# A change to a kernel

A Trainium2 kernel in raw Bass. Each change is traced through the code before it is run; then its result is given, and at the end why.

## The inputs

The reference program's inputs, by name, type and shape:

~~~text
x: float32 [32, 128, 128]
ctx_1024: float32 [32, 128, 128]
L0_xattn_Wq: float32 [128, 128]
L0_xattn_Wk: float32 [128, 128]
L0_xattn_Wv: float32 [128, 128]
L0_xattn_Wo: float32 [128, 128]
L0_ffn_norm_weight: float32 [128]
L0_ffn_router_w: float32 [8, 128]
L0_ffn_sw1: float32 [128, 512]
L0_ffn_sb1: float32 [512]
L0_ffn_sw2: float32 [512, 128]
L0_ffn_sb2: float32 [128]
L0_ffn_ew1: float32 [8, 128, 512]
L0_ffn_eb1: float32 [8, 512]
L0_ffn_ew2: float32 [8, 512, 128]
L0_ffn_eb2: float32 [8, 128]
L1_xattn_w_q: float32 [128, 128]
L1_xattn_w_k: float32 [128, 128]
L1_xattn_w_v: float32 [128, 128]
L1_xattn_w_o: float32 [128, 128]
L1_ffn_Wg: float32 [8, 128]
L1_ffn_ln_scale: float32 [8, 128]
L1_ffn_ln_bias: float32 [8, 128]
L1_ffn_W1: float32 [8, 128, 32]
L1_ffn_b1: float32 [8, 32]
L1_ffn_W2: float32 [8, 32, 128]
L1_ffn_b2: float32 [8, 128]
~~~

## The kernel

This version passes the check below. Parts that the changes do not touch are left out, as marked.

~~~python
from contextlib import ExitStack
import numpy as np
import concourse.bass as bass
from concourse import mybir
P = 128
B = 32
H, D = 16, 8
BLK = 8
GB = 4
G = B // GB
GT = GB * P
E0, HID = 8, 512
# ... lines 13 to 15 left out
SLOTS = 3
# ... lines 17 to 19 left out
Q_TERMS = (0, 0, 0, 1, 1, 2)
K_TERMS = (0, 1, 2, 0, 1, 0)
STACK_ROWS = 16 * len(Q_TERMS)
# ... lines 23 to 33 left out
EPS_LN, EPS_RMS, EPS_TOP = 1e-5, 1e-8, 1e-6
# ... lines 35 to 41 left out
def wait(eng, sem, value):
    if not (isinstance(value, int) and value <= 0):
        eng.wait_ge(sem, value)
# ... lines 45 to 54 left out
class Kernel:
# ... lines 56 to 59 left out
    def sb(self, name, shape, dtype=F32):
        return self.ctx.enter_context(self.nc.sbuf_tensor(name, shape, dtype))
    def sem(self, name):
        self.open_sems.append(self.nc.alloc_semaphore(name=name))
        return self.open_sems[-1]
# ... lines 65 to 71 left out
        for sem, value in counts:
            wait(eng, sem, value)
    def sems(self, prefix, names):
        return {n: self.sem(f"{prefix}_{n}") for n in names.split()}
# ... lines 76 to 91 left out
            self.head_rows = self.sb("head_rows", [P, 2, BLK, P], BF16)
# ... lines 93 to 99 left out
            self.half = self.sb("half", [P, 8])
            self.zero = self.sb("zero", [P, 1])
# ... lines 102 to 109 left out
    def consts(self):
        nc = self.nc
        done = self.const_done = nc.alloc_semaphore(name="const_done")
        ii = self.sb("iota_int", [P, 8], mybir.dt.int32)
        with nc.Block() as block:
            @block.gpsimd
            def _(pool):
# ... lines 117 to 122 left out
                nc.gpsimd.tensor_copy(self.ident16[:], self.ident[:]).then_inc(done, 1)
                nc.gpsimd.tensor_copy(self.iota8[:], ii[:]).then_inc(done, 1)
                nc.gpsimd.memset(self.half[:], -0.5).then_inc(done, 1)
                nc.gpsimd.memset(self.zero[:], 0.0).then_inc(done, 1)
                nc.gpsimd.memset(self.zeros[:], 0.0).then_inc(done, 1)
                nc.gpsimd.memset(self.slots[:], 0).then_inc(done, 1)
    def make_head_rows(self, pool, done, part):
        nc = self.nc
        if part == 0:
            nc.gpsimd.memset(self.head_rows[:], 0.0).then_inc(done, 1)
        pool.wait_ge(done, 1 + part)
        nc.gpsimd.affine_select(out=self.head_rows[:], in_=self.head_rows[:], compare_op=ALU.not_equal, fill=1.0,
                                base=-STACK_ROWS - BLK * part, pattern=[[-2 * BLK, 2], [-1, BLK], [0, P]],
                                channel_multiplier=1).then_inc(done, 1)
    def transpose_in(self, pe, bank, src, **kw):
        for j in range(GB):
            last = self.nc.tensor.transpose(self.psum[:, bank, j * P:(j + 1) * P], src[:, j * P:(j + 1) * P],
                                            self.ident[:])
        return last
# ... lines 142 to 157 stand in the diff
            v_all = sb("v", [P, B, P])
# ... lines 159 to 168 stand in the diff
            v_st = sb("v_st", [P, 2, 2 * V_HALF])
            v_par = v_st[:].rearrange("p r (n x) -> p r n x", n=2)[:, :, :, 0:BLK * V_COLS]
            v_heads = v_par.rearrange("p r n (m c) -> p r n m c", c=V_COLS)
            u = sb("u", [P, 2, P])
            rden = sb("rden", [P, BLK, 2])
# ... lines 174 to 176 left out
            t2 = [sb(f"t2_{n}", [P, GT]) for n in "qk"] if rope else None
            rot = [sb(f"rot_{n}", [P, GT]) for n in "qk"] if rope else None
            rest = [sb(f"rest_{n}", [P, GT]) for n in "qk"]
            w_q, w_qs, w_k, w_ks, w_v, w_o = (self.attn_w[:, n] for n in range(6))
            weights = ((w_q, w_qs), (w_k, w_ks))
# ... lines 182 to 192 stand in the diff
            y_heads = y[:].rearrange("p (n m d) -> p m n d", n=2, m=BLK)
            qk = "qk"
            def four(ap):
                return ap.rearrange("p (b t) -> p b t", b=GB)
            def at(t, offset, first=0):
                g, j = (t - offset) // GB + 2, (t - offset) % GB
                return g if j == first and 0 <= g < G else None
            def ring(g):
                return g % SLOTS, g // SLOTS + 1
            with nc.Block() as block:
                @block.sync
                def _(sp):
                    def load_c(g):
                        wait(sp, s["c_tr"], g - 1)
                        sp.dma_start(four(self.c_in[:, g % 2]), self.ins["ctx"][:, bass.ts(g, GB)],
                                     ).then_inc(c_in[g % 2], 16)
                    if l == 0:
                        sp.dma_start(self.x[:, 0:GB], self.ins["x"][:, 0:GB]).then_inc(x_in[0], 16)
                    load_c(0)
                    sp.dma_start(self.attn_w[:], self.ins[f"attn_w{l}"]).then_inc(s["w_in"], 16)
                    if rope:
                        sp.dma_start(self.rope_t[:], self.ins["rope"]).then_inc(s["w_in"], 16)
                    load_c(1)
                    if l == 0:
                        for g in range(1, G):
                            sp.dma_start(self.x[:, bass.ts(g, GB)], self.ins["x"][:, bass.ts(g, GB)],
                                         ).then_inc(x_in[g], 16)
                    def stack(g, w, part):
# ... lines 221 to 227 stand in the diff
                                continue
                            src = parts[w][:, g % 2, part]
                            if w == 0:
                                sp.dma_start(q_stack[16 * t:16 * t + 16, slot], src).then_inc(stacked[slot], 16)
                            else:
                                for par in range(2):
                                    r0 = 16 * t + 8 * par
                                    sp.dma_start(k_stack[r0:r0 + 8, par, slot], src[64 * par:64 * par + 64],
                                                 ).then_inc(stacked[slot], 16)
# ... lines 237 to 243 left out
                def _(pool):
# ... lines 245 to 247 left out
                    nc.gpsimd.memset(nm_cols[:], 0.0).then_inc(s["nm_zero"], 1)
                    nc.gpsimd.memset(v_st[:], 0.0).then_inc(s["v_zero"], 1)
                    pool.wait_ge(s["v_zero"], 1)
                    pool.wait_ge(s["nm_zero"], 1)
                    for r in range(2):
                        nc.gpsimd.memset(v_heads[:, r, :, :, D:D + 1], 1.0).then_inc(s["v_st"], 1)
                    def gather(b):
                        wait(pool, s["routed"], b - YG + 1)
                        for n in range(2):
                            pool.indirect_dma_start(yg[:, b % YG, n], None, self.ys[:],
# ... lines 258 to 268 stand in the diff
                        pool.wait_ge(s["t2_" + n], g + 1)
                        nc.gpsimd.tensor_tensor(rot[w][:], rot[w][:], t2[w][:], ALU.add).then_inc(s["rot_" + n], 1)
                    def remainder(w, g):
                        n = qk[w]
                        pool.wait_ge(s["high_" + n], g + 1)
                        wait(pool, s["low_" + n], g)
                        nc.gpsimd.tensor_tensor(rest[w][:], rot[w][:], parts[w][:, g % 2, 0], ALU.subtract,
                                                ).then_inc(s["rest_" + n], 1)
                    def low(w, g):
                        n = qk[w]
                        pool.wait_ge(s["mid_" + n], g + 1)
                        nc.gpsimd.tensor_tensor(parts[w][:, g % 2, 2], rest[w][:], parts[w][:, g % 2, 1], ALU.subtract,
                                                ).then_inc(s["low_" + n], 1)
                    def values(b):
                        pool.wait_ge(s["v_out"], b // GB + 1)
                        if b == 0:
                            pool.wait_ge(s["v_st"], 2)
                        wait(pool, s["pv"], 2 * (b - 1))
                        nc.gpsimd.tensor_copy(v_heads[:, b % 2, :, :, 0:D],
                                              v_all[:, b].rearrange("p (n m d) -> p n m d", n=2, d=D),
                                              ).then_inc(s["v_st"], 1)
                    def split(b):
                        r = b % 2
                        pool.wait_ge(s["negmax"], 4 * b + 4)
                        wait(pool, s["nm_tr"], b - 1)
                        nc.gpsimd.tensor_copy(nm_parts[:, r, :, 0], negmax[:, r]).then_inc(s["split_high"], 1)
# ... lines 295 to 345 stand in the diff
                        act.wait_ge(s["rest_" + n], g + 1)
                        nc.scalar.activation(parts[w][:, g % 2, 1], rest[w][:], ACT.Copy).then_inc(s["mid_" + n], 1)
                    def exp(unit, b):
                        n = 2 * b + unit
# ... lines 350 to 356 stand in the diff
                        wait(act, s["u_tr"], b)
                        nc.scalar.activation(u[:].rearrange("p a t -> p (a t)"), ps[:, PV_BANK, 0:2 * P], ACT.Copy,
                                             ).then_inc(s["u_out"], 1)
                    def copy_nm(b):
                        act.wait_ge(s["nm_tr"], b + 1)
                        wait(act, s["p2"], 2 * (b - SLOTS * GB) + 2)
                        rows = q_stack[STACK_ROWS:P, b // GB % SLOTS].rearrange(
                            "p (b j t) -> p b j t", b=BLK, j=GB)[:, :, b % GB]
                        nc.scalar.activation(rows, nm_psum[STACK_ROWS:P].unsqueeze(1).to_broadcast(
                            [MAX_ROWS, BLK, P]), ACT.Copy).then_inc(s["nm_out"], 1)
                    def copy_yT(b):
# ... lines 368 to 401 stand in the diff
                        if l == 0 and t >= 0 and t % GB == 1 and t < B:
                            rows = self.xs[:].rearrange("(c p) d -> p c d", p=P)
                            act.dma_start(rows[:, bass.ts(t // GB, n)], self.zeros[:].unsqueeze(1).to_broadcast([P, n, P]),
# ... lines 405 to 413 stand in the diff
                            rows = k_stack[STACK_ROWS:P, par, slot].rearrange("p (b j t) -> p b j t", b=BLK, j=GB)
                            nc.vector.tensor_copy(rows, self.head_rows[STACK_ROWS:P, par].unsqueeze(2).to_broadcast(
                                [P - STACK_ROWS, BLK, GB, P])).then_inc(s["zeroed"], 1)
                    def routed(b):
                        dve.wait_ge(gathered[b % YG], 32 * (b // YG + 1))
                        nc.vector.scalar_tensor_tensor(self.x[:, b], yg[:, b % YG, 0], self.gates[:, b, 0:1],
                                                       self.x[:, b], ALU.mult, ALU.add).then_inc(s["routed0"], 1)
                    def routed_second(b):
# ... lines 422 to 473 stand in the diff
                            wait(dve, s["split"], b - 1)
                        nc.vector.tensor_reduce(negmax[:, b % 2, :, 2 * unit:2 * unit + 2].rearrange("p n b -> p b n"),
                                                ps[:, P1_BANK + unit % 2].rearrange("p (b n t) -> p b n t", b=2, n=2),
                                                AX, ALU.max, negate=True).then_inc(s["negmax"], 1)
                    def add_x(b):
                        dve.wait_ge(s["o_mm"], b + 1)
                        nc.vector.tensor_tensor(self.x[:, b], ps[:, TAIL_BANK, 2 * P:3 * P], self.x[:, b], ALU.add,
                                                ).then_inc(s["x_add"], 1)
                    def normalise(b):
                        dve.wait_ge(s["u_tr"], b + 1)
                        nc.vector.reciprocal(rden[:], sums[:, :, :, D]).then_inc(s["den"], 1)
                        dve.wait_ge(s["den"], b + 1)
                        wait(dve, s["y_tr"], b)
# ... lines 487 to 563 stand in the diff
                        c0 = blk * GT + b % GB * P
                        return q_stack[0:rows, b // GB % SLOTS, c0:c0 + P]
                    def k_cols(b, blk, rows, par):
                        c0 = blk * GT + b % GB * P
                        return k_stack[0:rows, par, b // GB % SLOTS, c0:c0 + P]
                    def p1(b, unit):
                        wait(pe, s["negmax"], 4 * b + unit - 1)
                        for j in range(2):
                            blk = 2 * unit + j
                            last = nc.tensor.matmul(ps[:, P1_BANK + unit % 2, 2 * j * P:2 * (j + 1) * P],
                                                    q_cols(b, blk, STACK_ROWS), k_cols(b, blk, STACK_ROWS, slice(0, 2)),
                                                    start=True, stop=True)
# ... lines 576 to 586 stand in the diff
                        if half == 0:
                            pe.wait_ge(s["v_st"], b + 3)
                            wait(pe, s["u_out"], b)
                            if b + 1 < B:
                                pe.wait_ge(s["nm_out"], b + 2)
                        pe.wait_ge(s["exps"], 2 * b + half + 1)
# ... lines 593 to 598 left out
                        last.then_inc(s["pv"], 1)
                    def transpose_nm(b):
                        pe.wait_ge(s["split"], b + 1)
                        wait(pe, s["u_out"], b - 1)
                        nc.tensor.transpose(nm_psum, nm_cols[:, b % 2], self.ident16[:]).then_inc(s["nm_tr"], 1)
                    def output(b):
                        pe.wait_ge(s["yT"], b + 1)
                        nc.tensor.matmul(ps[:, TAIL_BANK, 2 * P:3 * P], yT[:], w_o, start=True, stop=True
                                         ).then_inc(s["o_mm"], 1)
                    def transpose_u(b):
                        pe.wait_ge(s["u_out"], b + 1)
                        wait(pe, s["x_add"], b)
                        for n in range(2):
                            last = nc.tensor.transpose(ps[:, TAIL_BANK, bass.ts(n, P)], u[:, n], self.ident[:])
                        last.then_inc(s["u_tr"], 1)
                    def transpose_y(b):
                        pe.wait_ge(s["y"], b + 1)
# ... lines 616 to 663 stand in the diff
                        if 0 <= t - 3 < B:
                            transpose_y(t - 3)
    def ffn0(self):
        nc, ps = self.nc, self.psum
        s = self.sems("f0", """small_in b2_rows sel tri iota b1_tr b2_tr b1_out b2_out b_hi b_rest b_mid b_low rows_zero
# ... lines 669 to 672 left out
        chunk_in = [self.sem(f"f0_chunk_in{r}") for r in range(CHUNKS_IN)]
        stored = [self.sem(f"f0_stored{r}") for r in range(CHUNKS_OUT)]
        experts_in = [self.sem(f"f0_experts_in{r}") for r in range(2)]
        UP_BANK, OUT_BANK, T_BANK, MISC_BANK, PFX_BANK = 0, 4, 5, 6, 7
        U_BANKS, H_BANKS, X_BANKS, A_BANKS = (0, 1), (2, 3), (5, 6), (4, 7)
# ... lines 678 to 680 left out
        xn = self.x_norm
        xT, outT = self.temp[:, 0:2], self.temp[:, 2]
        with ExitStack() as local:
            def sb(name, shape, dtype=F32):
                return local.enter_context(nc.sbuf_tensor(f"f0_{name}", shape, dtype))
# ... lines 686 to 698 left out
            bn = sb("bn", [P, 2, GB, 6])
            mv = sb("mv", [P, B, 2])
            veps = sb("veps", [P, B])
# ... lines 702 to 721 left out
            after = sb("after", [1, NSLOT, E0 - 1], BF16)
            blockf = sb("blockf", [1, NSLOT])
            block_of = sb("block_of", [1, NSLOT], U32)
            w_in = sb("w_in", [P, 2, 2, HID])
# ... lines 726 to 745 left out
            with nc.Block() as block:
# ... lines 747 to 827 left out
                def _(act):
# ... lines 829 to 846 left out
                    def high(g, hb):
                        act.wait_ge(s["relu"], HB * g + hb + 1)
                        wait(act, s["down"], HB * (g - 1) + hb + 1)
                        nc.scalar.activation(h_hi[:, hb], hid[:, hb], ACT.Copy).then_inc(s["h_hi"], 1)
# ... lines 851 to 904 left out
                def _(dve):
                    def statistics(g):
                        for j in range(GB):
                            last = nc.vector.bn_stats(bn[:, g % 2, j], self.x[:, GB * g + j])
                        last.then_inc(s["stats"], 1)
                        dve.wait_ge(s["stats"], g + 1)
                        for j in range(GB):
                            last = nc.vector.bn_aggr(mv[:, GB * g + j], bn[:, g % 2, j])
                        last.then_inc(s["mv"], 1)
                    def norm(g):
# ... lines 915 to 1020 left out
                        nc.vector.tensor_copy(self.slots[:], slotf[:]).then_inc(s["slot"], 1)
# ... lines 1022 to 1085 left out
                def _(pe):
# ... lines 1087 to 1163 left out
                    def block_up(k):
                        e = experts[k] = pe.value_load(block_of[0:1, k:k + 1], min_val=0, max_val=E0 - 1)
                        bank = ps[:, U_BANKS[k % 2]]
# ... lines 1167 to 1181 left out
                    def block_down(k):
                        e = experts.pop(k)
                        bank = ps[:, A_BANKS[k % 2]]
# ... lines 1185 to 1210 left out
    def ffn1(self):
        nc, ps = self.nc, self.psum
# ... lines 1213 to 1219 left out
        with ExitStack() as local:
            def sb(name, shape, dtype=F32):
                return local.enter_context(nc.sbuf_tensor(f"f1_{name}", shape, dtype))
# ... lines 1223 to 1233 left out
            bn = sb("bn", [P, 2, GB, 6])
            mv = sb("mv", [P, 2, GB, 2])
            veps = sb("veps", [P, 2, GB])
            rstd = sb("rstd", [P, 2, GB])
# ... lines 1238 to 1248 left out
            with nc.Block() as block:
# ... lines 1250 to 1306 left out
                def _(dve):
                    def statistics(g, which, src, stats, mvs, ready):
# ... lines 1309 to 1315 left out
                    def norm(g, which, src, dst, mvs, ready, read, done):
# ... lines 1317 to 1498 left out
~~~

## The check

Each version is built for the chip and then run in the instruction-level simulator with its race detector on. The run must end, and the outputs must be finite and agree with the reference within bounds. A version can fail by a data race, a semaphore race, a deadlock, NaN or inf, wrong values, a read of memory that it has not written, or a refusal by the build. The simulator fills memory that was never written with NaN and refuses most reads of bytes that still belong to an earlier tile.

## Change 1, to the kernel above

~~~diff
--- before.py
+++ after.py
@@ -142,16 +142,21 @@
     def attention(self, l):
         nc, ps = self.nc, self.psum
         rope = l == 0
-        s = self.sems(f"a{l}", """w_in stats mv veps rstd xn xn_tr c_tr xT cT mm_q mms_q mm_k mms_k v_mm
+        s = self.sems(f"a{l}", """w_in stats mv veps rstd xn xn_tr c_tr xT cT mm_q mm_k v_mm
             t1_q t2_q rot_q t1_k t2_k rot_k high_q high_k rest_q rest_k mid_q mid_k low_q low_k v_out
-            slot_ready zeroed head_rows p1 negmax nm_zero split_high split nm_tr nm_out
+            zeroed head_rows p1 negmax nm_zero split_high split nm_tr nm_out
             p2 exps v_zero v_st pv u_out u_tr den y y_tr yT o_mm x_add routed0 routed""")
         x_in = [self.sem(f"a{l}_x_in{g}") for g in range(G)]
         c_in = [self.sem(f"a{l}_c_in{r}") for r in range(2)]
         stacked = [self.sem(f"a{l}_stacked{r}") for r in range(SLOTS)]
         gathered = [self.sem(f"a{l}_gathered{r}") for r in range(YG)]
-        X_AT, V_AT, K_AT, Q_AT = (0, 3, 1, 2) if rope else (2, 1, 1, 3)
-        FIRST = -14
+        cleared = [self.sem(f"a{l}_cleared{r}") for r in range(SLOTS)]
+        C_AT, V_AT, K_AT, Q_AT, X_AT = (-4, -1, -2, 0, -2) if rope else (-4, -1, -3, 2, 1)
+        STAT_AT, NORM_AT = (-9, -4) if rope else (-6, -1)
+        HIGH_AT = (2, 2) if rope else (0, 0)
+        MID_AT = (3, 3) if rope else (1, 3)
+        GATHER = 16
+        FIRST = -17
         with ExitStack() as local:
             def sb(name, shape, dtype=F32):
                 return local.enter_context(nc.sbuf_tensor(f"a{l}_{name}", shape, dtype))
@@ -159,10 +164,10 @@
             parts = [sb(f"{n}_parts", [P, 2, 3, GT], BF16) for n in "qk"]
             q_stack = sb("q_stack", [P, SLOTS, BLK * GT], BF16)
             k_stack = sb("k_stack", [P, 2, SLOTS, BLK * GT], BF16)
-            bn = sb("bn", [P, GB, 6])
-            mv = sb("mv", [P, GB, 2])
-            veps = sb("veps", [P, GB])
-            rstd = sb("rstd", [P, GB])
+            bn = sb("bn", [P, 2, GB, 6])
+            mv = sb("mv", [P, 2, GB, 2])
+            veps = sb("veps", [P, 2, GB])
+            rstd = sb("rstd", [P, 2, GB])
             negmax = sb("negmax", [P, 2, 2, BLK])
             nm_cols = sb("nm_cols", [P, 2, P], BF16)
             nm_parts = nm_cols[:, :, STACK_ROWS:P].rearrange("p r (a n b) -> p r a n b", a=2, n=2)
@@ -182,11 +187,7 @@
             cos4 = self.rope_t[:, 0:1].to_broadcast([P, GB, P])
             sin4 = self.rope_t[:, 1:2].to_broadcast([P, GB, P])
             pt = self.temp[:].rearrange("p (r a) n -> p r (a n)", r=2).rearrange("p r (a b t) -> p r a b t", a=2, b=4)
-            P1_BANK, P2_BANK, PV_BANK, TAIL_BANK = 0, 2, 6, 7
-            A_BANK, B_BANK = 0, 1
-            K_BANK, KS_BANK = (A_BANK, B_BANK) if rope else (B_BANK, None)
-            Q_BANK, QS_BANK = (A_BANK, B_BANK) if rope else (B_BANK, None)
-            X_BANK = B_BANK if rope else A_BANK
+            P1_BANK, P2_BANK, A_BANK, B_BANK, PV_BANK, TAIL_BANK = 0, 2, 4, 5, 6, 7
             nm_psum = ps[:, PV_BANK].bitcast(BF16)[:, 4 * P:5 * P]
             sums = ps[:, TAIL_BANK, 0:2 * P].rearrange("p (m c) -> p m c", c=32)[:, :, 0:V_COLS].rearrange(
                 "p m (n d) -> p m n d", n=2)
@@ -221,7 +222,7 @@
                         slot = g % SLOTS
                         sp.wait_ge(s[("high_", "mid_", "low_")[part] + qk[w]], g + 1)
                         if part == 0 and w == 1:
-                            sp.wait_ge(s["slot_ready"], min(g, SLOTS - 1) + 1)
+                            sp.wait_ge(cleared[slot], 1)
                             wait(sp, s["p2"], 2 * GB * (g - SLOTS + 1))
                         for t in range(len(Q_TERMS)):
                             if (Q_TERMS, K_TERMS)[w][t] != part:
@@ -258,11 +259,11 @@
                                                     bass.IndirectOffsetOnAxis(self.slots[:, b, n:n + 1], 0),
                                                     ).then_inc(gathered[b % YG], 16)
                     def inverse_std(g):
-                        pool.wait_ge(s["mv"], 2 * g + 2)
-                        nc.gpsimd.tensor_scalar(veps[:], mv[:, :, 1], EPS_LN, None, ALU.add).then_inc(s["veps"], 1)
+                        pool.wait_ge(s["mv"], GB * (g + 1))
+                        nc.gpsimd.tensor_scalar(veps[:, g % 2], mv[:, g % 2, :, 1], EPS_LN, None, ALU.add).then_inc(s["veps"], 1)
                         pool.wait_ge(s["veps"], g + 1)
-                        wait(pool, s["xn"], 2 * g)
-                        nc.gpsimd.tensor_tensor(rstd[:], veps[:], self.half[:, 0:GB], ALU.pow).then_inc(s["rstd"], 1)
+                        wait(pool, s["xn"], 2 * (g - 1))
+                        nc.gpsimd.tensor_tensor(rstd[:, g % 2], veps[:, g % 2], self.half[:, 0:GB], ALU.pow).then_inc(s["rstd"], 1)
                     def rotate(w, g):
                         n = qk[w]
                         pool.wait_ge(s["t1_" + n], g + 1)
@@ -295,51 +296,47 @@
                         pool.wait_ge(s["split_high"], b + 1)
                         nc.gpsimd.tensor_tensor(nm_parts[:, r, :, 1], negmax[:, r], nm_parts[:, r, :, 0],
                                                 ALU.subtract).then_inc(s["split"], 1)
-                    for t in range(FIRST, B + 1):
+                    for t in range(FIRST, B + 2):
                         if 0 <= t - 1 < B:
-                            values(t - 1)
-                        g = at(t, X_AT - 3)
+                            split(t - 1)
+                        if 0 <= t - 2 < B:
+                            values(t - 2)
+                        for w, offset in ((1, K_AT), (0, Q_AT)):
+                            g = at(t, offset + 1)
+                            if rope and g is not None:
+                                rotate(w, g)
+                            g = at(t, offset + HIGH_AT[w])
+                            if rope and g is not None:
+                                remainder(w, g)
+                            g = at(t, offset + MID_AT[w])
+                            if g is not None:
+                                low(w, g)
+                        g = at(t, STAT_AT + 3)
                         if g is not None:
                             inverse_std(g)
-                        if rope:
-                            for w, offset in ((0, Q_AT), (1, K_AT)):
-                                g = at(t, offset)
-                                if g is not None:
-                                    rotate(w, g)
-                        if rope:
-                            for w, offset in ((1, K_AT + 1), (0, Q_AT + 1)):
-                                g = at(t, offset)
-                                if g is not None:
-                                    remainder(w, g)
-                        for w, offset in ((0, Q_AT + (2 if rope else 1)), (1, K_AT + (2 if rope else 1))):
-                            g = at(t, offset)
-                            if g is not None:
-                                low(w, g)
-                        if l == 1 and 0 <= t + 14 < B:
-                            gather(t + 14)
-                        if 0 <= t < B:
-                            split(t)
+                        if l == 1 and 0 <= t + GATHER < B:
+                            gather(t + GATHER)
                 @block.scalar
                 def _(act):
                     def copy_c(g):
                         act.wait_ge(s["c_tr"], g + 1)
                         wait(act, s["v_mm"], g - 1)
-                        wait(act, s["mms_k" if rope else "mm_k"], g - 1)
-                        nc.scalar.activation(self.cT[:, g % 2], ps[:, A_BANK], ACT.Copy).then_inc(s["cT"], 1)
+                        wait(act, s["mm_k"], (2 if rope else 1) * (g - 1))
+                        nc.scalar.activation(self.cT[:, g % 2], ps[:, B_BANK], ACT.Copy).then_inc(s["cT"], 1)
                     def copy_x(g):
                         act.wait_ge(s["xn_tr"], g + 1)
-                        wait(act, s["mms_q" if rope else "mm_q"], g - 1)
-                        nc.scalar.activation(self.xT[:, g % 2], ps[:, X_BANK], ACT.Copy).then_inc(s["xT"], 1)
+                        wait(act, s["mm_q"], (2 if rope else 1) * (g - 1))
+                        nc.scalar.activation(self.xT[:, g % 2], ps[:, B_BANK], ACT.Copy).then_inc(s["xT"], 1)
                     def copy_v(g):
                         act.wait_ge(s["v_mm"], g + 1)
-                        nc.scalar.activation(v_all[:, bass.ts(g, GB)], four(ps[:, A_BANK]), ACT.Copy).then_inc(s["v_out"], 1)
+                        nc.scalar.activation(v_all[:, bass.ts(g, GB)], four(ps[:, B_BANK]), ACT.Copy).then_inc(s["v_out"], 1)
                     def high(w, g):
                         n = qk[w]
                         act.wait_ge(s[("rot_" if rope else "mm_") + n], g + 1)
                         if g >= 2:
                             slot, turns = ring(g - 2)
                             act.wait_ge(stacked[slot], 16 * STACKS * turns)
-                        nc.scalar.activation(parts[w][:, g % 2, 0], rot[w][:] if rope else ps[:, (Q_BANK, K_BANK)[w]],
+                        nc.scalar.activation(parts[w][:, g % 2, 0], rot[w][:] if rope else ps[:, A_BANK],
                                              ACT.Copy).then_inc(s["high_" + n], 1)
                     def middle(w, g):
                         n = qk[w]
@@ -350,7 +347,7 @@
                         act.wait_ge(s["p2"], n + 1)
                         wait(act, s["pv"], n - 1)
                         nc.scalar.activation(pt[:, unit].rearrange("p a b t -> p (a b t)"),
-                                             ps[:, P2_BANK + 2 * unit:P2_BANK + 2 * unit + 2].rearrange("p a n -> p (a n)"),
+                                             ps[:, P2_BANK:P2_BANK + 2].rearrange("p a n -> p (a n)"),
                                              ACT.Exp, scale=SCALE).then_inc(s["exps"], 1)
                     def copy_u(b):
                         act.wait_ge(s["pv"], 2 * b + 2)
@@ -368,34 +365,30 @@
                         act.wait_ge(s["y_tr"], b + 1)
                         wait(act, s["o_mm"], b)
                         nc.scalar.activation(yT[:], ps[:, TAIL_BANK, 0:P], ACT.Copy).then_inc(s["yT"], 1)
+                    for slot in range(1, SLOTS):
+                        words = k_stack[0:STACK_ROWS, :, slot].bitcast(F32)
+                        nc.scalar.activation(words, self.zero[0:STACK_ROWS].unsqueeze(1).to_broadcast(
+                            [STACK_ROWS, 2, BLK * GT // 2]), ACT.Copy).then_inc(cleared[slot], 1)
                     for t in range(FIRST, B + 3):
+                        for w, offset in ((1, K_AT), (0, Q_AT)):
+                            g = at(t, offset + HIGH_AT[w])
+                            if g is not None:
+                                high(w, g)
+                            g = at(t, offset + MID_AT[w])
+                            if g is not None:
+                                middle(w, g)
                         if 0 <= t - 3 < B:
                             copy_u(t - 3)
-                        pieces = [(copy_c, 0), (copy_x, X_AT)]
-                        if V_AT < K_AT or not rope:
-                            pieces.append((copy_v, V_AT))
-                        for piece, offset in pieces:
-                            g = at(t, offset)
-                            if g is not None:
-                                piece(g)
-                        for w, offset in ((1, K_AT), (0, Q_AT)):
-                            g = at(t, offset + (1 if rope else 0))
-                            if g is not None:
-                                high(w, g)
-                        if rope:
-                            g = at(t, V_AT)
-                            if g is not None:
-                                copy_v(g)
-                        for w, offset in ((1, K_AT), (0, Q_AT)):
-                            g = at(t, offset + (2 if rope else 1))
-                            if g is not None:
-                                middle(w, g)
                         if 0 <= t - 2 < B:
                             exp(0, t - 2)
                         if 0 <= t - 1 < B:
                             copy_nm(t - 1)
                         if 0 <= t - 2 < B:
                             exp(1, t - 2)
+                        for piece, offset in ((copy_c, C_AT), (copy_v, V_AT), (copy_x, X_AT)):
+                            g = at(t, offset)
+                            if g is not None:
+                                piece(g)
                         if 0 <= t - 3 < B:
                             copy_yT(t - 3)
                         n = NSLOT * GB // B
@@ -405,9 +398,7 @@
                                           ).then_inc(self.cleared_rows, 16)
                 @block.vector
                 def _(dve):
-                    def prepare(slot):
-                        words = k_stack[0:STACK_ROWS, :, slot].bitcast(F32)
-                        nc.vector.memset(words, 0.0).then_inc(s["slot_ready"], 1)
+                    def head_columns(slot):
                         if l == 0:
                             dve.wait_ge(s["head_rows"], 3)
                         for par in range(2):
@@ -422,52 +413,46 @@
                         dve.wait_ge(s["routed0"], b + 1)
                         nc.vector.scalar_tensor_tensor(self.x[:, b], yg[:, b % YG, 1], self.gates[:, b, 1:2],
                                                        self.x[:, b], ALU.mult, ALU.add).then_inc(s["routed"], 1)
-                    def statistics(g, half):
-                        tiles = [2 * half, 2 * half + 1]
+                    def statistics(g, j):
+                        b = GB * g + j
                         if l == 0:
                             dve.wait_ge(x_in[g], 16)
                         else:
-                            for j in tiles:
-                                routed(GB * g + j)
-                            for j in tiles:
-                                routed_second(GB * g + j)
-                            dve.wait_ge(s["routed"], GB * g + 2 * half + 2)
-                        for j in tiles:
-                            last = nc.vector.bn_stats(bn[:, j], self.x[:, GB * g + j])
-                        last.then_inc(s["stats"], 1)
-                        dve.wait_ge(s["stats"], 2 * g + half + 1)
-                        wait(dve, s["rstd"], g)
-                        wait(dve, s["xn"], 2 * g)
-                        for j in tiles:
-                            last = nc.vector.bn_aggr(mv[:, j], bn[:, j])
-                        last.then_inc(s["mv"], 1)
+                            routed(b)
+                            routed_second(b)
+                            dve.wait_ge(s["routed"], b + 1)
+                        nc.vector.bn_stats(bn[:, g % 2, j], self.x[:, b]).then_inc(s["stats"], 1)
+                        dve.wait_ge(s["stats"], b + 1)
+                        wait(dve, s["rstd"], g - 1)
+                        wait(dve, s["xn"], 2 * (g - 1))
+                        nc.vector.bn_aggr(mv[:, g % 2, j], bn[:, g % 2, j]).then_inc(s["mv"], 1)
                     def norm(g, half):
-                        dve.wait_ge(s["mv"], 2 * g + 2)
+                        dve.wait_ge(s["mv"], GB * (g + 1))
                         dve.wait_ge(s["rstd"], g + 1)
                         wait(dve, s["xn_tr"], g)
                         for j in (2 * half, 2 * half + 1):
                             last = nc.vector.tensor_scalar(self.xn[:, j * P:(j + 1) * P], self.x[:, GB * g + j],
-                                                           mv[:, j, 0:1], rstd[:, j:j + 1], ALU.subtract, ALU.mult)
+                                                           mv[:, g % 2, j, 0:1], rstd[:, g % 2, j:j + 1], ALU.subtract, ALU.mult)
                         last.then_inc(s["xn"], 1)
                     def rotate(w, g):
                         n = qk[w]
-                        dve.wait_ge(s["mm_" + n], g + 1)
+                        dve.wait_ge(s["mm_" + n], 2 * g + 1)
                         wait(dve, s["high_" + n], g)
                         wait(dve, s["rest_" + n], g)
-                        nc.vector.tensor_tensor(four(rot[w][:]), four(ps[:, (Q_BANK, K_BANK)[w]]), cos4, ALU.mult,
+                        nc.vector.tensor_tensor(four(rot[w][:]), four(ps[:, A_BANK]), cos4, ALU.mult,
                                                 ).then_inc(s["t1_" + n], 1)
-                        dve.wait_ge(s["mms_" + n], g + 1)
+                    def rotate_swapped(w, g):
+                        n = qk[w]
+                        dve.wait_ge(s["mm_" + n], 2 * g + 2)
                         wait(dve, s["rot_" + n], g)
-                        nc.vector.tensor_tensor(four(t2[w][:]), four(ps[:, (QS_BANK, KS_BANK)[w]]), sin4, ALU.mult,
+                        nc.vector.tensor_tensor(four(t2[w][:]), four(ps[:, A_BANK]), sin4, ALU.mult,
                                                 ).then_inc(s["t2_" + n], 1)
                     def remainder(w, g):
                         n = qk[w]
-                        if rope:
-                            dve.wait_ge(s["rot_" + n], g + 1)
                         dve.wait_ge(s["high_" + n], g + 1)
                         wait(dve, s["low_" + n], g)
-                        nc.vector.tensor_tensor(rest[w][:], rot[w][:] if rope else ps[:, (Q_BANK, K_BANK)[w]],
-                                                parts[w][:, g % 2, 0], ALU.subtract).then_inc(s["rest_" + n], 1)
+                        nc.vector.tensor_tensor(rest[w][:], ps[:, A_BANK], parts[w][:, g % 2, 0], ALU.subtract,
+                                                ).then_inc(s["rest_" + n], 1)
                     def maxima(b, unit):
                         dve.wait_ge(s["p1"], 4 * b + unit + 1)
                         if unit == 0:
@@ -487,77 +472,67 @@
                         nc.vector.tensor_tensor(y_heads, sums[:, :, :, 0:D], rden[:].unsqueeze(3).to_broadcast([P, BLK, 2, D]),
                                                 ALU.mult).then_inc(s["y"], 1)
                     nc.vector.memset(ps[:, PV_BANK], 0.0).then_inc(s["zeroed"], 1)
-                    prepare(0)
+                    nc.vector.memset(k_stack[0:STACK_ROWS, :, 0].bitcast(F32), 0.0).then_inc(cleared[0], 1)
+                    head_columns(0)
                     if rope:
                         dve.wait_ge(s["w_in"], 32)
                     for t in range(FIRST, B + 4):
+                        for j in range(GB):
+                            g = at(t, STAT_AT + j)
+                            if g is not None:
+                                statistics(g, j)
+                        for half in range(2):
+                            g = at(t, NORM_AT + half)
+                            if g is not None:
+                                norm(g, half)
+                        for w, offset in ((1, K_AT), (0, Q_AT)):
+                            g = at(t, offset)
+                            if g is not None:
+                                (rotate if rope else remainder)(w, g)
+                            g = at(t, offset + 1)
+                            if rope and g is not None:
+                                rotate_swapped(w, g)
+                        if 0 <= t - 4 < B:
+                            add_x(t - 4)
                         if 0 <= t < B:
                             maxima(t, 0)
                             maxima(t, 1)
-                        if rope:
-                            for w, offset in ((1, K_AT), (0, Q_AT)):
-                                g = at(t, offset)
-                                if g is not None:
-                                    rotate(w, g)
-                        else:
-                            for w, offset in ((1, K_AT), (0, Q_AT)):
-                                g = at(t, offset)
-                                if g is not None:
-                                    remainder(w, g)
-                        if 0 <= t - 4 < B:
-                            add_x(t - 4)
-                        if 0 <= t < B:
-                            maxima(t, 2)
                         if 0 <= t - 3 < B:
                             normalise(t - 3)
                         if 0 <= t < B:
+                            maxima(t, 2)
                             maxima(t, 3)
-                        for half in range(2):
-                            g = at(t, X_AT - 2 + half)
-                            if g is not None:
-                                norm(g, half)
-                            g = at(t, X_AT - 4 + half)
-                            if g is not None:
-                                statistics(g, half)
-                        if t in (-4, -3):
-                            prepare(t + 5)
+                        if t in (-12, -8):
+                            head_columns(t // 4 + 4)
                 @block.tensor
                 def _(pe):
-                    def free(t, bank):
-                        g = at(t, 0)
-                        if g is not None and bank == A_BANK:
-                            pe.wait_ge(s["cT"], g + 1)
-                        g = at(t, X_AT)
-                        if g is not None and bank == X_BANK:
-                            pe.wait_ge(s["xT"], g + 1)
-                        g = at(t, V_AT)
-                        if g is not None and bank == A_BANK:
-                            pe.wait_ge(s["v_out"], g + 1)
-                        for w, offset in ((0, Q_AT), (1, K_AT)):
+                    def a_free(t):
+                        for w, offset in ((1, K_AT), (0, Q_AT)):
                             g = at(t, offset)
-                            if g is not None and rope:
-                                pe.wait_ge(s[("t1_", "t2_")[bank] + qk[w]], g + 1)
-                            if g is not None and not rope and bank == B_BANK:
-                                pe.wait_ge(s["rest_" + qk[w]], g + 1)
+                            if g is not None:
+                                pe.wait_ge(s[("t1_" if rope else "rest_") + qk[w]], g + 1)
+                            g = at(t, offset + 1)
+                            if rope and g is not None:
+                                pe.wait_ge(s["t2_" + qk[w]], g + 1)
+                    def b_free(t):
+                        for done, offset in (("cT", C_AT), ("v_out", V_AT), ("xT", X_AT)):
+                            g = at(t, offset)
+                            if g is not None:
+                                pe.wait_ge(s[done], g + 1)
                     def transpose_c(g):
                         pe.wait_ge(c_in[g % 2], 16 * (g // 2 + 1))
-                        self.transpose_in(pe, A_BANK, self.c_in[:, g % 2]).then_inc(s["c_tr"], 1)
+                        self.transpose_in(pe, B_BANK, self.c_in[:, g % 2]).then_inc(s["c_tr"], 1)
                     def transpose_x(g):
                         pe.wait_ge(s["xn"], 2 * g + 2)
-                        self.transpose_in(pe, X_BANK, self.xn).then_inc(s["xn_tr"], 1)
-                    def product(w, g):
-                        n = qk[w]
+                        self.transpose_in(pe, B_BANK, self.xn).then_inc(s["xn_tr"], 1)
+                    def product(w, g, swapped):
                         pe.wait_ge(s[("xT", "cT")[w]], g + 1)
-                        rhs = (self.xT, self.cT)[w][:, g % 2]
-                        nc.tensor.matmul(ps[:, (Q_BANK, K_BANK)[w]], weights[w][0], rhs, start=True, stop=True,
-                                         ).then_inc(s["mm_" + n], 1)
-                        if rope:
-                            nc.tensor.matmul(ps[:, (QS_BANK, KS_BANK)[w]], weights[w][1], rhs, start=True, stop=True,
-                                             ).then_inc(s["mms_" + n], 1)
+                        nc.tensor.matmul(ps[:, A_BANK], weights[w][swapped], (self.xT, self.cT)[w][:, g % 2],
+                                         start=True, stop=True).then_inc(s["mm_" + qk[w]], 1)
                     def product_v(g):
                         pe.wait_ge(s["cT"], g + 1)
                         for j in range(GB):
-                            last = nc.tensor.matmul(ps[:, A_BANK, bass.ts(j, P)], self.cT[:, g % 2, bass.ts(j, P)], w_v,
+                            last = nc.tensor.matmul(ps[:, B_BANK, bass.ts(j, P)], self.cT[:, g % 2, bass.ts(j, P)], w_v,
                                                     start=True, stop=True)
                         last.then_inc(s["v_mm"], 1)
                     def q_cols(b, blk, rows):
@@ -576,11 +551,11 @@
                         last.then_inc(s["p1"], 1)
                     def p2(b, half):
                         pe.wait_ge(s["nm_out"], b + 1)
-                        wait(pe, s["exps"], 2 * (b - 1) + half + 1)
+                        wait(pe, s["exps"], 2 * b + half)
                         for par in range(2):
                             for j in range(4):
                                 blk = 4 * half + j
-                                last = nc.tensor.matmul(ps[:, P2_BANK + 2 * half + par, bass.ts(j, P)],
+                                last = nc.tensor.matmul(ps[:, P2_BANK + par, bass.ts(j, P)],
                                                         k_cols(b, blk, P, par), q_cols(b, blk, P), start=True, stop=True)
                         last.then_inc(s["p2"], 1)
                     def pv(b, half):
@@ -616,48 +591,41 @@
                         nc.tensor.transpose(ps[:, TAIL_BANK, 0:P], y[:], self.ident[:]).then_inc(s["y_tr"], 1)
                     pe.wait_ge(s["w_in"], 32 if rope else 16)
                     for t in range(FIRST, B + 4):
+                        for w, offset in ((1, K_AT), (0, Q_AT)):
+                            for swapped in range(2 if rope else 1):
+                                g = at(t, offset + swapped)
+                                if g is not None:
+                                    for back in range(1, GB):
+                                        a_free(t - back)
+                                    product(w, g, swapped)
+                        if 0 <= t - 3 < B:
+                            pv(t - 3, 1)
+                        if 0 <= t - 2 < B:
+                            if t == 2:
+                                pe.wait_ge(s["zeroed"], 1 + 2 * SLOTS)
+                            p2(t - 2, 0)
+                        if 0 <= t - 4 < B:
+                            output(t - 4)
                         if 0 <= t < B:
                             if t % GB == 0:
                                 slot, turns = ring(t // GB)
                                 pe.wait_ge(stacked[slot], 16 * STACKS * turns)
-                            if t == 0:
-                                free(-1, 0)
                             p1(t, 0)
-                            if t == 0:
-                                free(-1, 1)
                             p1(t, 1)
-                        if 0 <= t - 3 < B:
-                            pv(t - 3, 1)
-                        if t < 0:
-                            free(t - 1, 0)
-                            free(t - 1, 1)
-                        else:
-                            wait(pe, s["negmax"], 4 * min(t, B - 1) + 2)
-                        for piece, offset in ((transpose_c, 0), (transpose_x, X_AT), (product_v, V_AT)):
+                        if 0 <= t - 1 < B:
+                            transpose_nm(t - 1)
+                        for piece, offset in ((transpose_c, C_AT), (product_v, V_AT), (transpose_x, X_AT)):
                             g = at(t, offset)
                             if g is not None:
+                                for back in range(1, GB):
+                                    b_free(t - back)
                                 piece(g)
-                        for w, offset in ((1, K_AT), (0, Q_AT)):
-                            g = at(t, offset)
-                            if g is not None:
-                                product(w, g)
-                        if 0 <= t - 2 < B:
-                            if t == 2:
-                                pe.wait_ge(s["zeroed"], 1 + 2 * SLOTS)
-                            p2(t - 2, 0)
-                        if 0 <= t - 1 < B:
-                            transpose_nm(t - 1)
-                        if 0 <= t - 4 < B:
-                            output(t - 4)
+                        if 0 <= t - 3 < B:
+                            transpose_u(t - 3)
                         if 0 <= t - 2 < B:
                             p2(t - 2, 1)
                         if 0 <= t < B:
-                            free(t, 0)
                             p1(t, 2)
-                        if 0 <= t - 3 < B:
-                            transpose_u(t - 3)
-                        if 0 <= t < B:
-                            free(t, 1)
                             p1(t, 3)
                         if 0 <= t - 2 < B:
                             pv(t - 2, 0)
~~~

### Trace

1. Hunks in order.
 - Names: `mms_*` and `slot_ready` go, `cleared[3]` comes; new offsets, `GATHER = 16`, `FIRST = -17`.
 - `bn`, `mv`, `veps`, `rstd` gain a two-deep axis.
 - Banks: P1 0-1, P2 2-3, A 4, B 5, PV 6, TAIL 7.
 - SP: the clear wait is per slot.
 - Pool: `inverse_std` indexed by g%2, step order changed, `split` and `values` one step later.
 - ACT: copies read B, `high` reads A, `exp` reads only banks 2-3, slots 1 and 2 are cleared here, reordered.
 - DVE: `head_columns`, one-tile statistics, `rotate_swapped`, reordered.
 - PE: `a_free`/`b_free`, products into A, transposes and V into B, `p2` single-buffered, reordered.

2. Timing of `at`: offset o puts group g at t = 4g + o - 8.
 - Rope: statistics start at 4g-17, rstd at 4g-14, norm at 4g-12 and 4g-11. C is at 4g-12, X at 4g-10, V at 4g-9, K at 4g-10 and 4g-9, Q at 4g-8 and 4g-7.
 - Plain: statistics 4g-14, rstd 4g-11, norm 4g-9 and 4g-8, C 4g-12, K 4g-11, V 4g-9, X 4g-7, Q 4g-6.
 - The earliest, g=0, is t=-17, equal to FIRST. The last Pool needs are split(31) at t=32 and values(31) at t=33; `range(FIRST, B + 2)` reaches 33.

3. Is bank A overwritten before it is read? In rope the four products fall on t mod 4 = 2, 3, 0, 1, one each step.
 - `a_free(t - back)` for back 1 to 3 waits for t1 or t2 of the three preceding products. The product four steps back was covered by the product after it on PE.
 - Plain: K on residue 1, Q on residue 2. ACT `high` and DVE `remainder` both read A, but the latter has `dve.wait_ge(s["high_" + n], g + 1)`, so they never overlap, and PE waits on `rest_`, which follows both.
 - Counts: `mm_` rises by two per group in rope; the waits are 2g+1 and 2g+2, and copies wait `2*(g-1)`. They agree.

4. Bank B. Rope residues are C 0, X 2, V 3; plain C 0, X 1, V 3. `b_free` waits cT, v_out, xT, whose increments are on the only readers, ACT's copies. No two pieces share a step.

5. Single-buffered P2: `wait(pe, s["exps"], 2 * b + half)`.
 - For b=5, half 0 it needs 10, which is exp(1,4); half 1 needs 11, which is exp(0,5). Each is the immediately preceding reader of banks 2-3.
 - Can it hang? At step t PE issues p2(t-2,0), later p2(t-2,1); between them ACT runs exp(0,t-2), needing only the former and pv(t-3,0). Then copy_nm(t-1) needs transpose_nm(t-1), which PE issues before p2(t-2,1). exp(1,t-2) follows. No cycle.

6. PV bank: transpose_nm(t-1) needs split t and u_out t-2 (copy_u(t-3), after pv(t-3,1), which PE issued earlier this step). pv(t-2,0) waits `nm_out` t, so copy_nm(t-1) has finished reading the bank. The PE order pv(.,1), transpose_nm, pv(.,0) is kept, so the has_written behaviour is as it was.

7. TAIL bank: output(t-4) waits yT; add_x(t-4) waits o_mm; transpose_u(t-3) has `wait(pe, s["x_add"], b)` with b = t-3, which is add_x(t-4). DVE runs add_x before maxima(t,0), and PE issues output before p1(t,0). normalise(t-3) stands before maxima(t,2); transpose_u(t-3) stands before p1(t,2). Both queues agree.

8. Does ACT `high(K, g)`, now first in its step, block on something ACT issues later? It waits for stacked of g-2, hence low_q of g-2, hence mid_q of g-2.
 - `MID_AT[w]` with w=1 for K: plain is (1,3), so Q middle is at Q_AT+1, t = 4g-5, and K middle at K_AT+3, t = 4g-8.
 - For g-2 the Q middle is at 4g-13, before high(K, g) at 4g-11. Had the pair been read the other way, it would be the same step behind `high`; it is not.
 - Rope: Q middle of g-2 at 4g-13, high(K, g) at 4g-8.
 - SP's p2 wait for g-2 asks 8(g-4), so b up to 4g-17, ended by PE step 4g-14.

9. Chain on Pool and DVE. Rope K: t2 at offset+1, Pool `rotate` same step, ACT `high` offset+2, Pool `remainder` offset+2, ACT `middle` and Pool `low` offset+3. Each waits on an equal or earlier step. In plain, middle K at offset+3 precedes the next remainder's `low` wait, one step later.
 - `values(b)` at Pool step b+2 waits pv(b-2,1), PE step b+1; pv(b,0), at the end of step b+2, waits v_st b+3. Closed.

10. Two-deep statistics. `bn_aggr` for g waits rstd g-1, meaning group g-2's rstd finished after veps had read mv, and xn 2(g-1), group g-2's norm. The rstd write waits xn 2(g-1). `mv` counts one per tile, and the waits use GB*(g+1). Tile 4g+3 is taken at STAT_AT+3, Pool's step for inverse_std.

11. Gather(b) at Pool step b-16 feeds `routed(b)` at DVE step b-14. The reuse wait reaches routed(b-YG), DVE step b-YG-14, not later than the gather for YG of 2 or more. YG's line is left out.

12. Clearing. ACT reads `self.zero`, written in the constants block, broadcast to [96,2,2048], and writes an fp32 view of k_stack with the same shape; the operands are SBUF only. It fills rows 0-95, while `head_columns` fills 96-127.
 - SP waits `cleared[slot]` 1 before the K copies, and PE's stacked wait comes after those. `zeroed` totals 1+6=7, the PE wait; slots 1 and 2 come at t=-12 and -8, as t//4+4 gives 1 and 2.
 - Each `cleared` semaphore has one incrementer. Three semaphores go and three come.

13. transpose_c is now at 4g-12, so input loads matter. The SP loop holding load_c(g+2) is left out. Should it follow all stacking of g, that needs low_q at Pool step 4g-5 in either layer, one step before transpose_c(g+2) at 4g-4. No cycle shows.

14. Weighing: every altered bank has its last reader named in a wait, and each cross-engine wait goes back to an equal or earlier step. The riskiest access is p2's reuse of banks 2-3, closed by `wait(pe, s["exps"], 2 * b + half)`; next is high(K) in the plain layer, closed by `MID_AT[w]`. The unseen SP loop leaves some doubt about a hang. The forecast is a pass.

Verdict before the run: it passes the check (chance of passing: 86 in 100).

### Result

The version passed the check. It also gave the right result on a Trainium2 chip.

## Why change 1 passed

A near version deadlocked:

~~~text
DeadlockException: Deadlock detected!
simulate(): machine quiescent with 26 timeline(s) still parked — deadlock:
  core 0 I-1391: parked on SemWait { wait: SyncWait { sync_type: semaphore, id: 108, ant_name: Some("a0_xn"), wait_mode: sem_ge_imm, wait_value: Some(2), wait_reg: None }, receive_overhead_ns: 7 }
  core 0 I-2265: parked on SemWait { wait: SyncWait { sync_type: semaphore, id: 108, ant_name: Some("a0_xn"), wait_mode: sem_ge_imm, wait_value: Some(2), wait_reg: None }, receive_overhead_ns: 29 }
[cut]
~~~

From that version to this one:

~~~diff
--- before.py
+++ after.py
@@ -165,8 +165,8 @@
             q_stack = sb("q_stack", [P, SLOTS, BLK * GT], BF16)
             k_stack = sb("k_stack", [P, 2, SLOTS, BLK * GT], BF16)
-            bn = sb("bn", [P, GB, 6])
-            mv = sb("mv", [P, GB, 2])
-            veps = sb("veps", [P, GB])
-            rstd = sb("rstd", [P, GB])
+            bn = sb("bn", [P, 2, GB, 6])
+            mv = sb("mv", [P, 2, GB, 2])
+            veps = sb("veps", [P, 2, GB])
+            rstd = sb("rstd", [P, 2, GB])
             negmax = sb("negmax", [P, 2, 2, BLK])
             nm_cols = sb("nm_cols", [P, 2, P], BF16)
@@ -261,8 +261,8 @@
                     def inverse_std(g):
                         pool.wait_ge(s["mv"], GB * (g + 1))
-                        nc.gpsimd.tensor_scalar(veps[:], mv[:, :, 1], EPS_LN, None, ALU.add).then_inc(s["veps"], 1)
+                        nc.gpsimd.tensor_scalar(veps[:, g % 2], mv[:, g % 2, :, 1], EPS_LN, None, ALU.add).then_inc(s["veps"], 1)
                         pool.wait_ge(s["veps"], g + 1)
-                        wait(pool, s["xn"], 2 * g)
-                        nc.gpsimd.tensor_tensor(rstd[:], veps[:], self.half[:, 0:GB], ALU.pow).then_inc(s["rstd"], 1)
+                        wait(pool, s["xn"], 2 * (g - 1))
+                        nc.gpsimd.tensor_tensor(rstd[:, g % 2], veps[:, g % 2], self.half[:, 0:GB], ALU.pow).then_inc(s["rstd"], 1)
                     def rotate(w, g):
                         n = qk[w]
@@ -422,9 +422,9 @@
                             routed_second(b)
                             dve.wait_ge(s["routed"], b + 1)
-                        nc.vector.bn_stats(bn[:, j], self.x[:, b]).then_inc(s["stats"], 1)
+                        nc.vector.bn_stats(bn[:, g % 2, j], self.x[:, b]).then_inc(s["stats"], 1)
                         dve.wait_ge(s["stats"], b + 1)
-                        wait(dve, s["rstd"], g)
-                        wait(dve, s["xn"], 2 * g)
-                        nc.vector.bn_aggr(mv[:, j], bn[:, j]).then_inc(s["mv"], 1)
+                        wait(dve, s["rstd"], g - 1)
+                        wait(dve, s["xn"], 2 * (g - 1))
+                        nc.vector.bn_aggr(mv[:, g % 2, j], bn[:, g % 2, j]).then_inc(s["mv"], 1)
                     def norm(g, half):
                         dve.wait_ge(s["mv"], GB * (g + 1))
@@ -433,5 +433,5 @@
                         for j in (2 * half, 2 * half + 1):
                             last = nc.vector.tensor_scalar(self.xn[:, j * P:(j + 1) * P], self.x[:, GB * g + j],
-                                                           mv[:, j, 0:1], rstd[:, j:j + 1], ALU.subtract, ALU.mult)
+                                                           mv[:, g % 2, j, 0:1], rstd[:, g % 2, j:j + 1], ALU.subtract, ALU.mult)
                         last.then_inc(s["xn"], 1)
                     def rotate(w, g):
~~~

It could most easily have broken in statistics, where DVE waits on a count that DVE itself raises later. The rule, from the code: an in-order queue must not wait on an increment that it issues further on.

In layer 0 `statistics(g, j)` runs at step 4g-17+j and `norm(g, half)` at 4g-12+half. The near version had `wait(dve, s["xn"], 2 * g)`. At step -13 `statistics(1, 0)` asked for xn 2, but `norm(0, 0)` and `norm(0, 1)` come at -12 and -11 on the same queue. The message shows two instructions parked on `a0_xn` with value 2. They are likely DVE's `statistics(1, 0)` and PE's `transpose_x(0)`; the message names no engine. Pool is excluded by the code, since `inverse_std(1)` first needs mv 8.

Here the wait is `2 * (g - 1)`: group 1 waits for nothing, and group 2, at step -9, needs xn 2, already issued. The looser wait is sound because `mv` and `rstd` are indexed by `g % 2`, so group g overwrites only what norm(g-2) read. Bank g%2 of `bn` is safe because norm(g-2) earlier waited on its `mv` count. The kernel before the change kept `2 * g` safely: `norm(0, 1)` stood at step -9 and `statistics(1, 0)` at -8.

The trace in hindsight. Step 10 decided it, but only for overwriting: it checks counts and lifetimes, and never asks whether norm(g-2) is issued before statistics(g) on DVE. Step 2's numbers answer that: 4g-19 against 4g-17. Step 14's "each cross-engine wait" passes over this same-engine wait, which the near run shows to be the real risk.

One number is false. Step 8: "ended by PE step 4g-14"; p2 of block 4g-17 runs at step b+2, so 4g-15. Its conclusion stands.

Step 13 rested on the left-out SP loop, and step 11 on `YG`, whose line is left out; the pass settles the doubt about a hang for this program.

To carry over. When a change moves one stage earlier on an in-order engine queue, check each wait on a count that the same queue raises: its increments must be issued first, and a looser wait needs buffers of matching depth.
